# A change to a kernel

A Trainium2 kernel in raw Bass for eight cores. Each change is traced through the code before it is run; then its result is given, and at the end why.

## The inputs

From the reference program:

~~~python
kernel_name = 'mk_seq_preln_d1_jaxref_1024_6810e4'
def setup_inputs(seed: int = 0):
    np.random.seed(seed)
    _w = jnp.asarray
    def _L0_attn_setup():
        import jax, jax.numpy as jnp
        import numpy as np
        D_MODEL = 1024
        N_HEAD = 16
        HEAD_DIM = D_MODEL // N_HEAD
        LN_EPS = 1e-05
        def _split_heads(y, B, T):
            return y.reshape(B, T, N_HEAD, HEAD_DIM).transpose(1, 0, 2, 3)
        def _layernorm(y, gamma, beta):
            mu = jnp.mean(y, axis=-1, keepdims=True)
            var = jnp.mean(jnp.square(y - mu), axis=-1, keepdims=True)
            return (y - mu) * jax.lax.rsqrt(var + LN_EPS) * gamma + beta
        key = jax.random.key(seed)
        ks = jax.random.split(key, 8)
        B, T = (2, 2048)
        s = 1.0 / np.sqrt(D_MODEL)
        x = jax.random.normal(ks[0], (B, T, D_MODEL), dtype=jnp.float32)
        Wq = jax.random.uniform(ks[1], (D_MODEL, D_MODEL), jnp.float32, -s, s)
        Wk = jax.random.uniform(ks[2], (D_MODEL, D_MODEL), jnp.float32, -s, s)
        Wv = jax.random.uniform(ks[3], (D_MODEL, D_MODEL), jnp.float32, -s, s)
        Wg = jax.random.uniform(ks[4], (D_MODEL, D_MODEL), jnp.float32, -s, s)
        Wo = jax.random.uniform(ks[5], (D_MODEL, D_MODEL), jnp.float32, -s, s)
        gamma = jnp.ones((D_MODEL,), jnp.float32)
        beta = jnp.zeros((D_MODEL,), jnp.float32)
        return {'x': x, 'Wq': Wq, 'Wk': Wk, 'Wv': Wv, 'Wg': Wg, 'Wo': Wo, 'gamma': gamma, 'beta': beta}
    _L0_attn_in = _L0_attn_setup()
    def _L0_ffn_setup():
        import jax, jax.numpy as jnp
        import numpy as np
        DIM = 1024
        HIDDEN = 3072
        SCALE = 1.0 / 127.0
        def _dequant(w_int, dtype):
            return w_int.astype(dtype) * jnp.asarray(SCALE, dtype)
        key = jax.random.key(seed)
        k_x, k_g, k_u, k_d = jax.random.split(key, 4)
        x = jax.random.normal(k_x, (4, 2048, DIM), dtype=jnp.float32)
        w_gate = jax.random.randint(k_g, (HIDDEN, DIM), -127, 128, dtype=jnp.int32)
        w_up = jax.random.randint(k_u, (HIDDEN, DIM), -127, 128, dtype=jnp.int32)
        w_down = jax.random.randint(k_d, (DIM, HIDDEN), -127, 128, dtype=jnp.int32)
        return {'x': x, 'w_gate': w_gate, 'w_up': w_up, 'w_down': w_down}
    _L0_ffn_in = _L0_ffn_setup()
    _d = {
        "L0_attn_x": _L0_attn_in["x"],
        "L0_attn_Wq": _L0_attn_in["Wq"],
        "L0_attn_Wk": _L0_attn_in["Wk"],
        "L0_attn_Wv": _L0_attn_in["Wv"],
        "L0_attn_Wg": _L0_attn_in["Wg"],
        "L0_attn_Wo": _L0_attn_in["Wo"],
        "L0_attn_gamma": _L0_attn_in["gamma"],
        "L0_attn_beta": _L0_attn_in["beta"],
        "L0_ffn_w_gate": _L0_ffn_in["w_gate"],
        "L0_ffn_w_up": _L0_ffn_in["w_up"],
        "L0_ffn_w_down": _L0_ffn_in["w_down"],
    }
    _x0 = _d["L0_attn_x"]
    _d["L0_attn_x"] = jax.random.normal(jax.random.fold_in(jax.random.key(seed), 1), (1, 16384, 1024), dtype=_x0.dtype)
    del _x0
    return _d
~~~

## The kernel

This version passes the check below. Parts that the changes do not touch are left out, as marked.

~~~python
import numpy as np
import concourse.bass as bass
import concourse.mybir as mybir
from concourse.bass_utils import run_bass_kernel_spmd
F32 = mybir.dt.float32
BF16 = mybir.dt.bfloat16
I32 = mybir.dt.int32
AF = mybir.ActivationFunctionType
ALU = mybir.AluOpType
NCORES = 8
D = 1024
C = 64
TILE = 128
T_OWN = 2048
WU = 256
T_ALL = T_OWN + WU
HID = 3072
NHC = HID // TILE
SCL = 1.0 / 127.0
EPS = 1e-5
NW = 18
NT = [2, 4, 4, 4, 4]
TB = [0, 2, 6, 10, 14]
NG = 5
V_RING = 7
NS = 6
NKT = 4
F_EARLY = 4
def group_of(w):
    return 0 if w < 2 else 1 + (w - 2) // 4
def place(w):
    return w if w < 2 else (w - 2) % 4
# ... lines 33 to 47 left out
def hidden_order():
    early = [(hc, t4) for t4 in range(3) for hc in range(F_EARLY)]
    late = [(hc, 3) for hc in range(F_EARLY)]
    rest = [(hc, t4) for hc in range(F_EARLY, NHC) for t4 in range(4)]
    return early, late, rest
def order():
    out = []
    tiles = ("G", "V", "K", "Q", "F", "KT")
    def take(queue, n):
        got = []
        while queue and n:
            got.append(queue.pop(0))
            n -= got[-1][0] in tiles
        while queue and queue[0][0] not in tiles and not n:
            got.append(queue.pop(0))
        return got
# ... lines 64 to 67 left out
    for hf in range(2):
# ... lines 69 to 96 left out
    early, late, last = hidden_order()
    for g in range(1, NG):
        if g + 1 < NG:
# ... lines 100 to 102 left out
                for n in range(8):
                    queue.insert(i + 1 + 2 * n, ("x2t", n))
                i = queue.index(("V", NW - 3, 0))
                for n in (8, 9):
                    queue.insert(i + 2 * (n - 8), ("x2t", n))
                queue[i:i] = [("wgu", hc) for hc in range(F_EARLY)]
            counts = [(2, 1, 2, 1, 2)] * 4
        else:
            queue = [("F", hc, t4, k) for hc, t4 in early for k in "gu"]
            counts = [(2, 1, 0, 1, 1), (2, 1, 0, 1, 1), (1, 1, 0, 1, 1), (1, 1, 0, 1, 1)]
        for i in range(4):
            w = TB[g] + i
            n = counts[i]
            out.append(("A", w))
            out += take(queue, n[0])
            out.append(("B", w))
# ... lines 119 to 146 left out
    def __init__(self, sem):
        self.n = {}
        self.last = (sem, 0)
    def saw(self, sem):
        self.n[sem.name] = self.n.get(sem.name, 0) + 1
        self.last = (sem, self.n[sem.name])
def build_program():
    nc = bass.Bass("TRN2", target_bir_lowering=False)
    xs = nc.dram_tensor("xs", [T_ALL, D], F32, kind="ExternalInput")
    wqT = nc.dram_tensor("wqT", [D, D], F32, kind="ExternalInput")
    wkT = nc.dram_tensor("wkT", [D, D], F32, kind="ExternalInput")
    wvT = nc.dram_tensor("wvT", [D, D], F32, kind="ExternalInput")
    wgT = nc.dram_tensor("wgT", [D, D], F32, kind="ExternalInput")
    woT = nc.dram_tensor("woT", [D, D], F32, kind="ExternalInput")
    gamT = nc.dram_tensor("gamT", [TILE, 8], F32, kind="ExternalInput")
    betT = nc.dram_tensor("betT", [TILE, 8], F32, kind="ExternalInput")
    wgi = nc.dram_tensor("wgi", [D, HID], I32, kind="ExternalInput")
    wui = nc.dram_tensor("wui", [D, HID], I32, kind="ExternalInput")
    wdi = nc.dram_tensor("wdi", [HID, D], I32, kind="ExternalInput")
    out = nc.dram_tensor("out", [T_OWN, D], F32, kind="ExternalOutput")
    x2d = nc.dram_tensor("x2d", [T_OWN, D], F32)
    a2d = nc.dram_tensor("a2d", [10 * TILE, D], BF16)
    tri = np.triu(np.ones((C, C), np.float32))
    maskt = nc.inline_tensor(np.tile(tri, (2, 8)), "mask_rep")
# ... lines 171 to 173 left out
    KB = 1024
    BASE = 16512
    def at(name, cols, dtype, kb):
        return nc.alloc_sbuf_tensor_at(name, [TILE, cols], dtype, offset=int(BASE + kb * KB))
# ... lines 178 to 183 left out
    s_q = [at(f"s_q{i}", 4096, BF16, 96 + 8 * i) for i in range(2)]
    s_k = [at(f"s_k{i}", 4096, BF16, 112 + 8 * i) for i in range(2)]
    s_V = [at(f"s_V{i}", D, BF16, 128 + 2 * i) for i in range(V_RING)]
    s_VS = [at(f"s_VS{i}", D, BF16, 142 + 2 * i) for i in range(2)]
    s_km = [at(f"s_km{i}", D, BF16, 146 + 2 * i) for i in range(2)]
    s_x = [at(f"s_x{i}", D, F32, 150 + 4 * i) for i in range(2)]
    s_xn = [at(f"s_xn{i}", D, BF16, 158 + 2 * i) for i in range(2)]
    s_e = [at(f"s_e{i}", 512, F32, 162 + 2 * i) for i in range(2)]
    s_S = [at(f"s_S{i}", 512, BF16, 166 + i) for i in range(4)]
    s_P = [at(f"s_P{i}", D, BF16, 170 + 2 * i) for i in range(2)]
    s_y = [at(f"s_y{i}", D, BF16, 174 + 2 * i) for i in range(2)]
    s_sq = at("s_sq", D, BF16, 178)
    s_h = [at(f"s_h{i}", 512, BF16, 180 + i) for i in range(3)]
    s_ht = at("s_ht", 512, F32, 183)
    s_xr = [at(f"s_xr{i}", D, F32, 185 + 4 * i) for i in range(2)]
    s_a2 = [at(f"s_a2{i}", D, BF16, 193 + 2 * i) for i in range(2)]
    s_mask = at("s_mask", 512, BF16, 197)
    s_bw = at("s_bw", D, BF16, 198)
# ... lines 202 to 204 left out
    c_one = s_c[:, 2 * TILE:2 * TILE + 1]
    s_eps = at("s_eps", 1, F32, 202)
    s_gam = at("s_gam", 8, F32, 201)
    s_bet = at("s_bet", 8, F32, 201.0625)
    s_st = [at(f"s_st{i}", 32, F32, 201.125 + 0.125 * i) for i in range(6)]
# ... lines 210 to 212 left out
    s_x2T = at("s_x2T", 16 * D, BF16, 0)
    s_wgu = [at(f"s_wgu{i}", 2048, BF16, 32 + 4 * i) for i in range(4)]
    s_hff = [at(f"s_hff{i}", 2048, BF16, 48 + 4 * i) for i in range(NHC)]
    s_wd = at("s_wd", NHC * D, BF16, 144)
    s_x2 = [at(f"s_x2{i}", D, F32, 192 + 4 * i) for i in range(2)]
    s_act = [at(f"s_act{i}", 512, F32, 203 + 2 * i) for i in range(2)]
    p_ring = [nc.alloc_psum_tensor(f"p_r{i}", [TILE, 512], F32) for i in range(3)]
    p_b = [nc.alloc_psum_tensor(f"p_b{i}", [TILE, 512], F32) for i in range(2)]
    p_s = [nc.alloc_psum_tensor(f"p_s{i}", [TILE, 512], F32) for i in range(2)]
    p_m = nc.alloc_psum_tensor("p_m", [TILE, 512], F32)
    S = nc.alloc_semaphore
    w_in = {n: S(f"w_{n}") for n in ("wg0", "wg1", "wk", "wv", "wq", "wo", "sq", "c")}
    x_in = [S(f"x_in{i}") for i in range(NS)]
    xt_in = [S(f"xt_in{i}") for i in range(8)]
    kt_in = [S(f"kt_in{i}") for i in range(2)]
    xr_in = [S(f"xr_in{i}") for i in range(2)]
    x2_out = [S(f"x2_out{i}") for i in range(2)]
    a2_out = [S(f"a2_out{i}") for i in range(2)]
    x2t_in = [S(f"x2t_in{i}") for i in range(8)]
    wgu_in = [S(f"wgu_in{i}") for i in range(4)]
    wd_in = S("wd_in")
    rs_in = [S(f"rs_in{i}") for i in range(2)]
    o_out = [S(f"o_out{i}") for i in range(2)]
    pe_g, pe_l, pe_v, pe_k, pe_q = S("pe_g"), S("pe_l"), S("pe_v"), S("pe_k"), S("pe_q")
    pe_wo, pe_qk, pe_st, pe_y = S("pe_wo"), S("pe_qk"), S("pe_st"), S("pe_y")
    pe_t, pe_kt = S("pe_t"), S("pe_kt")
    pe_ys, pe_o, pe_f, pe_d = S("pe_ys"), S("pe_o"), S("pe_f"), S("pe_d")
    a_e, a_S, a_E, a_v, a_sq, a_si = S("a_e"), S("a_S"), S("a_E"), S("a_v"), S("a_sq"), S("a_si")
    a_r1 = S("a_r1")
    a_xn, a_a2, a_m, a_ry = S("a_xn"), S("a_a2"), S("a_m"), S("a_ry")
    v_m, v_s1, v_k, v_q, v_ec = S("v_m"), S("v_s1"), S("v_k"), S("v_q"), S("v_ec")
    v_bw, v_wo, v_mask, v_add, v_h, v_y = S("v_bw"), S("v_wo"), S("v_mask"), S("v_add"), S("v_h"), S("v_y")
    v_xn, v_t, v_km = S("v_xn"), S("v_t"), S("v_km")
    v_ys, v_o, v_s2, v_hff, v_res = S("v_ys"), S("v_o"), S("v_s2"), S("v_hff"), S("v_res")
    g_vs, g_xb, g_gb = S("g_vs"), S("g_xb"), S("g_gb")
    steps = order()
    RING = {"T": 1, "KT": 1, "G": 1, "L": 1, "V": 1, "K": 1, "Q": 1, "F": 1, "D": 1, "C": 2, "wo": 4}
    p_ring = p_ring + p_b + p_s
    bank = {}
    n_ring = 0
    n_banks = 7
    for st in steps:
        if st == ("A", 0):
            n_ring, n_banks = 0, 3
        for i in range(RING.get(st[0], 0)):
            if st[0] == "wo" and i >= 2:
                bank[(*st, i)] = 1 + i
            else:
                bank[(*st, i)] = n_ring % n_banks
                n_ring += 1
    f_at = {}
    for st in steps:
        if st[0] == "F" and st[3] == "g":
            f_at[st[1:3]] = len(f_at)
    n_of = {}
    for st in steps:
        if st[0] == "G":
            n_of[st[1:]] = len(n_of)
    sums = [st[1:] for st in steps if st[0] == "L"]
    assert sums == list(n_of)
    def decays(g):
        return 1 + max(n_of[(TB[g] + i, hf)] for i in range(NT[g]) for hf in range(2))
    def real(w):
        return w - 2
    def turned(w):
        g, wl = group_of(w), place(w)
        return xt_in[4 * (g % 2) + wl], 16 * (g // 2)
    def rows_of(w):
        if w < NS:
            return s_xs[w], x_in[w], 16
        return s_x[w % 2], x_in[w % 2], 16 * ((w - NS) // 2 + 2)
    def attention_over(e):
        e.wait_ge(pe_o, 32)
        e.wait_ge(a_a2, 16)
        e.wait_ge(x2_out[0], 16 * 8)
        e.wait_ge(x2_out[1], 16 * 8)
        for i in range(4, 8):
            e.wait_ge(x2t_in[i], 16 * 2)
    def tensor_program(t):
        busy = [None] * 7
        def ring(key):
            b = bank[key]
            if busy[b] is not None:
                t.wait_ge(*busy[b])
            return b
        for st in steps:
            kind = st[0]
            if kind == "T":
# ... lines 301 to 305 left out
                for q in range(4):
                    mm = t.matmul(p_ring[b][:, TILE * q:TILE * (q + 1)],
                                  s_xn[w % 2][:, 512 * hf + TILE * q:512 * hf + TILE * (q + 1)],
                                  c_id, start=True, stop=True)
                mm.then_inc(pe_t, 1)
                busy[b] = (v_t, 2 * w + hf + 1)
            elif kind == "KT":
# ... lines 313 to 316 left out
                for q in range(4):
                    at_k = 1024 * wl + 512 * hf + TILE * q
                    mm = t.matmul(p_ring[b][:, TILE * q:TILE * (q + 1)], s_k[g % 2][:, at_k:at_k + TILE],
                                  c_id, start=True, stop=True)
                mm.then_inc(pe_kt, 1)
                busy[b] = (v_km, 2 * w + hf + 1)
            elif kind == "G":
# ... lines 324 to 358 left out
            elif kind in ("K", "Q"):
# ... lines 360 to 369 left out
                if kind == "K":
                    mm.then_inc(pe_k, 1)
                    busy[b] = (v_k, 8 * g + p + 1)
                else:
                    mm.then_inc(pe_q, 1)
                    busy[b] = (v_q, 8 * (g - 1) + p + 1)
            elif kind == "wo":
                t.wait_ge(w_in["wo"], 16)
                t.wait_ge(g_gb, 2)
                for i in range(4):
# ... lines 380 to 382 left out
                    for j in range(8):
                        mm = t.matmul(p_ring[b][:], lhs[:, TILE * j:TILE * (j + 1)],
                                      s_wo[:, D * j + 512 * hf:D * j + 512 * (hf + 1)],
                                      start=(j == 0), stop=(j == 7))
                    mm.then_inc(pe_wo, 1)
                    busy[b] = (v_bw, i + 1) if i < 2 else (v_wo, 14 + i - 1)
            elif kind == "A":
                w = st[1]
                g, wl, r = group_of(w), place(w), w - 2
                if w >= 2:
                    t.wait_ge(v_k, 8 * (g + 1))
                    t.wait_ge(v_q, 8 * g)
                    for par in range(2):
                        if r:
                            t.wait_ge(a_sq, 2 * (r - 1) + par + 1)
                            t.wait_ge(v_y, 2 * (r - 1) + par + 1)
                        else:
                            t.wait_ge(*busy[3 + par])
                        for h in range(16):
                            hp, p = h % 2, h // 2
                            rows = slice(64 * hp, 64 * (hp + 1))
                            at_c = 512 * p + TILE * wl + C * par
                            at_k = 1024 * wl + TILE * p + C * par
                            mm = t.matmul(p_b[par][rows, C * p:C * (p + 1)],
                                          s_k[g % 2][rows, at_k:at_k + C],
                                          s_q[g % 2][rows, at_c:at_c + C], start=True, stop=True)
                        mm.then_inc(pe_qk, 1)
                if w < NKT:
                    t.wait_ge(v_km, 2 * (w + 1))
                else:
                    t.wait_ge(kt_in[w % 2], 16 * (w // 2 - NKT // 2 + 1))
                t.wait_ge(a_v, 2 * (w + 1))
                for par in range(2):
                    if w:
                        t.wait_ge(v_add, 2 * (w - 1) + par + 1)
                    elif busy[5 + par] is not None:
                        t.wait_ge(*busy[5 + par])
                    rows = slice(C * par, C * (par + 1))
                    for h in range(16):
                        hp, p = h % 2, h // 2
                        mm = t.matmul(p_s[par][64 * hp:64 * (hp + 1), C * p:C * (p + 1)],
                                      s_km[w % 2][rows, 64 * h:64 * (h + 1)],
                                      s_V[w % V_RING][rows, 64 * h:64 * (h + 1)], start=True, stop=True)
                    mm.then_inc(pe_st, 1)
            elif kind == "B":
                w = st[1]
                g, wl, r = group_of(w), place(w), w - 2
                t.wait_ge(g_vs, 2 * (r + 1))
                for par in range(2):
                    t.wait_ge(v_mask, 2 * r + par + 1)
                    t.wait_ge(v_h, 2 * w + par)
                    s_hc = s_h[(2 * w + par) % 3]
                    for h in range(16):
                        hp, p = h % 2, h // 2
                        rows = slice(64 * hp, 64 * (hp + 1))
                        out_ap = p_b[par][rows, C * p:C * (p + 1)]
                        s_v = s_V[w % V_RING] if hp == par else s_VS[w % 2]
                        t.matmul(out_ap, s_v[rows, 64 * h:64 * (h + 1)],
                                 s_P[w % 2][rows, 512 * par + C * p:512 * par + C * (p + 1)],
                                 start=True, stop=False)
                        at_c = 512 * p + TILE * wl + C * par
                        mm = t.matmul(out_ap, s_hc[rows, 64 * p:64 * (p + 1)],
                                      s_q[g % 2][rows, at_c:at_c + C], start=False, stop=True)
                    mm.then_inc(pe_y, 1)
            elif kind == "C":
                w = st[1]
                r = w - 2
                t.wait_ge(v_y, 2 * (r + 1))
                if r >= 8:
                    t.wait_ge(v_ys, r - 7)
                c0 = 2 * (r % 8)
                for j in range(8):
                    t.matmul(p_m[:, c0:c0 + 1], s_y[w % 2][:, TILE * j:TILE * (j + 1)], c_one,
                             start=(j == 0), stop=(j == 7))
                t.wait_ge(a_sq, 2 * (r + 1))
                for j in range(8):
                    mm = t.matmul(p_m[:, c0 + 1:c0 + 2], s_sq[:, TILE * j:TILE * (j + 1)], c_one,
                                  start=(j == 0), stop=(j == 7))
                mm.then_inc(pe_ys, 1)
                if r == 0:
                    t.wait_ge(v_wo, 16)
                for hf in range(2):
                    b = ring((*st, hf))
                    for j in range(8):
                        mm = t.matmul(p_ring[b][:], s_y[w % 2][:, TILE * j:TILE * (j + 1)],
                                      s_wo[:, D * j + 512 * hf:D * j + 512 * (hf + 1)],
                                      start=(j == 0), stop=(j == 7))
                    mm.then_inc(pe_o, 1)
                    busy[b] = (v_o, 2 * r + hf + 1)
            elif kind == "F":
                hc, t4, what = st[1:]
# ... lines 474 to 481 left out
                for j in range(8):
                    mm = t.matmul(p_ring[b][:], s_wgu[hc % 4][:, at_w + TILE * j:at_w + TILE * (j + 1)],
                                  s_x2T[:, 4096 * t4 + 512 * j:4096 * t4 + 512 * (j + 1)],
                                  start=(j == 0), stop=(j == 7))
                mm.then_inc(pe_f, 1)
                busy[b] = (a_si, i + 1) if what == "g" else (v_hff, i + 1)
            elif kind == "D":
# ... lines 489 to 493 left out
                for hc in range(NHC):
                    mm = t.matmul(p_ring[b][:], s_hff[hc][:, TILE * ts:TILE * (ts + 1)],
                                  s_wd[:, D * hc + 512 * hf:D * hc + 512 * (hf + 1)],
                                  start=(hc == 0), stop=(hc == NHC - 1))
                mm.then_inc(pe_d, 1)
                busy[b] = (v_res, 2 * ts + hf + 1)
    def vector_program(v):
        own = Own(v_m)
        def moments(src, st, sem):
            for hf in range(2):
                v.bn_stats(st[:, 6 * hf:6 * hf + 6], src[:, 512 * hf:512 * (hf + 1)]).then_inc(v_m, 1)
                own.saw(v_m)
            v.wait_ge(*own.last)
            v.bn_aggr(st[:, 12:14], st[:, 0:12]).then_inc(v_m, 1)
            own.saw(v_m)
            v.wait_ge(*own.last)
            v.tensor_scalar(st[:, 15:16], st[:, 12:13], -1.0, None, ALU.mult).then_inc(sem, 1)
            own.saw(sem)
# ... lines 512 to 515 left out
        for st in steps:
# ... lines 517 to 584 left out
            elif kind == "wm":
                j = st[1]
                for hf in range(2):
                    v.wait_ge(pe_wo, 3 + hf)
                    part = s_wo[:, D * j + 512 * hf:D * j + 512 * (hf + 1)]
                    v.scalar_tensor_tensor(part, part, s_gam[:, j:j + 1], p_ring[bank[("wo", 2 + hf)]][:],
                                           ALU.mult, ALU.subtract).then_inc(v_wo, 1)
                    own.saw(v_wo)
            elif kind == "A":
                w = st[1]
                g, wl, r = group_of(w), place(w), w - 2
                if w >= 2:
                    for par in range(2):
                        v.wait_ge(pe_qk, 2 * r + par + 1)
                        v.tensor_tensor(s_P[w % 2][:, 512 * par:512 * (par + 1)], p_b[par][:],
                                        s_mask[:], ALU.mult).then_inc(v_mask, 1)
                        own.saw(v_mask)
                for par in range(2):
                    ci = 2 * w + par
                    v.wait_ge(pe_st, ci + 1)
                    v.wait_ge(*((v_h, ci) if ci else own.last))
                    v.tensor_tensor(s_ht[:], p_s[par][:], s_h[ci % 3][:], ALU.add).then_inc(v_add, 1)
                    own.saw(v_add)
                    v.wait_ge(*own.last)
                    e0 = 8 * (2 * wl + par)
                    v.tensor_tensor(
                        s_h[(ci + 1) % 3][:].rearrange("p (q o) -> p q o", o=C),
                        s_ht[:].rearrange("p (q o) -> p q o", o=C),
                        s_ec[g % 2][:, e0:e0 + 8].unsqueeze(2).broadcast_to([TILE, 8, C]),
                        ALU.mult).then_inc(v_h, 1)
                    own.saw(v_h)
            elif kind == "B":
                w = st[1]
                r = w - 2
                if r >= 2:
                    v.wait_ge(pe_o, 2 * (r - 1))
                for par in range(2):
                    v.wait_ge(pe_y, 2 * r + par + 1)
                    v.tensor_copy(
                        s_y[w % 2][:].rearrange("p (q c o) -> p q c o", q=8, o=C)[:, :, par, :],
                        p_b[par][:].rearrange("p (q o) -> p q o", o=C)).then_inc(v_y, 1)
                    own.saw(v_y)
            elif kind == "C":
                w = st[1]
                r = w - 2
                sm = s_st[2 + w % 2]
                c0 = 2 * (r % 8)
                v.wait_ge(pe_ys, r + 1)
                if r >= 2:
                    v.wait_ge(v_o, 2 * (r - 1))
                v.tensor_scalar(sm[:, 0:2], p_m[:, c0:c0 + 2], 1.0 / D, None, ALU.mult).then_inc(v_m, 1)
                own.saw(v_m)
                v.wait_ge(*own.last)
                v.scalar_tensor_tensor(sm[:, 2:3], sm[:, 0:1], sm[:, 0:1], sm[:, 1:2],
                                       ALU.mult, ALU.subtract).then_inc(v_ys, 1)
                own.saw(v_ys)
                v.wait_ge(a_ry, r + 1)
                v.wait_ge(g_xb, r + 1)
                for hf in range(2):
                    v.wait_ge(pe_o, 2 * r + hf + 1)
                    half = s_xr[w % 2][:, 512 * hf:512 * (hf + 1)]
                    v.scalar_tensor_tensor(half, p_ring[bank[(*st, hf)]][:], sm[:, 4:5], half,
                                           ALU.mult, ALU.add).then_inc(v_o, 1)
                    own.saw(v_o)
            elif kind == "ln2":
                w = st[1]
                r = w - 2
                v.wait_ge(v_o, 2 * (r + 1))
                if r >= 2:
                    v.wait_ge(a_a2, r - 1)
                moments(s_xr[w % 2], s_st[4 + w % 2], v_s2)
            elif kind == "F" and st[3] == "u":
                hc, t4 = st[1:3]
                i = f_at[(hc, t4)]
                v.wait_ge(pe_f, 2 * (i + 1))
                v.wait_ge(a_si, i + 1)
                if hc == F_EARLY and t4 == 0:
                    attention_over(v)
                v.scalar_tensor_tensor(s_hff[hc][:, 512 * t4:512 * (t4 + 1)], p_ring[bank[(*st, 0)]][:],
                                       SCL * SCL, s_act[i % 2][:], ALU.mult, ALU.mult).then_inc(v_hff, 1)
                own.saw(v_hff)
            elif kind == "D":
                ts, hf = st[1:]
                v.wait_ge(pe_d, 2 * ts + hf + 1)
                v.wait_ge(rs_in[ts % 2], 16 * (ts // 2 + 1))
                half = s_x2[ts % 2][:, 512 * hf:512 * (hf + 1)]
                v.tensor_tensor(half, p_ring[bank[(*st, 0)]][:], half, ALU.add).then_inc(v_res, 1)
                own.saw(v_res)
    def scalar_program(s):
        own = Own(a_m)
        def roots(sm, sem):
            s.activation(sm[:, 16:17], sm[:, 13:14], AF.Ln, bias=s_eps[:]).then_inc(a_m, 1)
            own.saw(a_m)
            s.wait_ge(*own.last)
            s.activation(sm[:, 14:15], sm[:, 16:17], AF.Exp, scale=-0.5).then_inc(sem, 1)
            own.saw(sem)
        def normed(dst, src, sm, free, sem):
            roots(sm, a_m)
            s.wait_ge(*own.last)
            s.activation(sm[:, 17:18], sm[:, 15:16], AF.Copy, scale=sm[:, 14:15]).then_inc(a_m, 1)
            own.saw(a_m)
            s.wait_ge(*own.last)
            if free is not None:
                s.wait_ge(*free)
            s.activation(dst[:], src[:], AF.Identity, scale=sm[:, 14:15], bias=sm[:, 17:18]).then_inc(sem, 1)
            own.saw(sem)
        s.wait_ge(v_m, 2)
        s.activation(s_st[5][:, 16:17], s_eps[:], AF.Ln).then_inc(a_m, 1)
        own.saw(a_m)
        for st in steps:
            kind = st[0]
            if kind == "G":
                n = n_of[st[1:]]
                s.wait_ge(pe_g, n + 1)
                if n >= 2:
                    s.wait_ge(a_S, n - 1)
                s.activation(s_e[n % 2][:], p_ring[bank[(*st, 0)]][:], AF.Exp, scale=-1.0).then_inc(a_e, 1)
                s.wait_ge(a_e, n + 1)
                if n >= 4:
                    s.wait_ge(pe_l, n - 3)
                s.activation(s_S[n % 4][:], s_e[n % 2][:], AF.Ln, bias=1.0).then_inc(a_S, 1)
            elif kind == "ln1" and st[1] < NS:
                w = st[1]
                s.wait_ge(v_s1, w + 1)
                roots(s_st[w % 2], a_r1)
            elif kind == "n1" and st[1] >= NS:
                w = st[1]
                s.wait_ge(v_s1, w + 1)
                free = (pe_t, 2 * (w - 1)) if w < NS + 2 else turned(w - 2)
                normed(s_xn[w % 2], s_x[w % 2], s_st[w % 2], free, a_xn)
            elif kind == "C":
                r = st[1] - 2
                sm = s_st[2 + r % 2]
                s.wait_ge(v_ys, r + 1)
                s.activation(sm[:, 3:4], sm[:, 2:3], AF.Ln, scale=-1.0, bias=s_eps[:]).then_inc(a_m, 1)
                own.saw(a_m)
                s.wait_ge(*own.last)
                s.activation(sm[:, 4:5], sm[:, 3:4], AF.Exp, scale=-0.5).then_inc(a_ry, 1)
                own.saw(a_ry)
            elif kind == "n2":
                w = st[1]
                r = w - 2
                s.wait_ge(v_s2, r + 1)
                if r < 2:
                    free = None
# ... lines 730 to 734 left out
            elif kind == "L":
                w, hf = st[1:]
                g, wl = group_of(w), place(w)
                s.wait_ge(pe_l, n_of[(w, hf)] + 1)
                if g >= 2 and wl == 0 and hf == 0:
                    if g > 2:
                        s.wait_ge(pe_y, 2 * real(TB[g - 1]))
                    else:
                        s.wait_ge(pe_st, 4)
                cum = p_ring[bank[(*st, 0)]][:]
                s.activation(
                    s_q[g % 2][:].rearrange("p (q t) -> p q t", q=8)[:, 4 * hf:4 * hf + 4, TILE * wl:TILE * (wl + 1)],
                    cum.rearrange("p (q t) -> p q t", q=4), AF.Exp, scale=-1.0).then_inc(a_E, 1)
                at_w = 1024 * wl + 512 * hf
                s.activation(s_k[g % 2][:, at_w:at_w + 512], cum, AF.Exp, scale=1.0).then_inc(a_E, 1)
            elif kind == "V":
                w, hf = st[1:]
                s.wait_ge(pe_v, 2 * w + hf + 1)
                if w >= V_RING and hf == 0:
                    s.wait_ge(pe_st, 2 * (w - V_RING + 1))
                    if w - V_RING >= 2:
                        s.wait_ge(pe_y, 2 * (real(w - V_RING) + 1))
                        s.wait_ge(g_vs, 2 * (real(w - V_RING) + 1))
                s.activation(s_V[w % V_RING][:, 512 * hf:512 * (hf + 1)], p_ring[bank[(*st, 0)]][:],
                             AF.Copy).then_inc(a_v, 1)
            elif kind == "B":
                w = st[1]
                r = w - 2
                if r:
                    s.wait_ge(pe_ys, r)
                for par in range(2):
                    s.wait_ge(v_y, 2 * r + par + 1)
                    s.activation(
                        s_sq[:].rearrange("p (q c o) -> p q c o", q=8, o=C)[:, :, par, :],
                        p_b[par][:].rearrange("p (q o) -> p q o", o=C), AF.Square).then_inc(a_sq, 1)
            elif kind == "F" and st[3] == "g":
                hc, t4 = st[1:3]
                i = f_at[(hc, t4)]
                s.wait_ge(pe_f, 2 * i + 1)
                if i >= 2:
                    s.wait_ge(v_hff, i - 1)
                s.activation(s_act[i % 2][:], p_ring[bank[(*st, 0)]][:], AF.Silu, scale=SCL).then_inc(a_si, 1)
    def sync_program(sy):
        def load_x(w):
            x, sem, n = rows_of(w)
            if w >= NS:
                sy.wait_ge(*((v_xn, w - NS + 1) if w < NS + 2 else (a_xn, w - NS - 1)))
            sy.dma_start(out=x[:], in_=xs.ap()[TILE * w:TILE * (w + 1), :]).then_inc(sem, 16)
        def turn_k(w):
            g, wl = group_of(w), place(w)
            sy.wait_ge(v_k, 8 * (g + 1))
            if w >= 2:
                sy.wait_ge(pe_st, 2 * (w - 1))
            sy.dma_start(
                out=s_km[w % 2][:].rearrange("p (q c) -> p q c", c=TILE),
                in_=s_k[g % 2][:, 1024 * wl:1024 * (wl + 1)],
                transpose=True).then_inc(kt_in[w % 2], 16)
        load_x(0)
        load_x(1)
        for st in steps:
# ... lines 795 to 797 left out
            elif kind == "n1" and st[1] >= NS:
# ... lines 799 to 801 left out
                if g >= 2:
                    sy.wait_ge(pe_v, 2 * TB[g - 1])
                    sy.wait_ge(pe_k, 8 * (g - 1))
                sy.dma_start(
                    out=s_xT[g % 2][:].rearrange("p (j q c) -> p j q c", j=8, q=4)[:, :, wl, :],
                    in_=s_xn[w % 2][:].rearrange("p (j c) -> p j c", j=8),
                    transpose=True).then_inc(turned(w)[0], 16)
                if w + 2 < NW:
                    load_x(w + 2)
            elif kind == "B":
                if st[1] + 2 < NW:
                    turn_k(st[1] + 2)
            elif kind == "xr":
                w = st[1]
                r = w - 2
                if r < 2:
                    sy.wait_ge(v_xn, w + 1)
# ... lines 819 to 822 left out
            elif kind == "ln2":
                w = st[1]
                r = w - 2
                sy.wait_ge(v_o, 2 * (r + 1))
                sy.dma_start(out=x2d.ap()[TILE * r:TILE * (r + 1), :], in_=s_xr[w % 2][:]).then_inc(x2_out[w % 2], 16)
            elif kind == "n2":
# ... lines 829 to 833 left out
                else:
                    sy.wait_ge(pe_k, 8 * NG)
                    sy.dma_start(
                        out=s_x2T[:].rearrange("p (s j q c) -> p s j q c", s=4, j=8, q=4)[:, r // 4, :, r % 4, :],
                        in_=s_a2[w % 2][:].rearrange("p (j c) -> p j c", j=8),
                        transpose=True).then_inc(x2t_in[2 * (r // 4) + r % 2], 16)
            elif kind == "x2t":
                r = st[1]
# ... lines 842 to 868 left out
    def gpsimd_program(g_):
        def load_w(s_w, w, sem):
            g_.dma_start(out=s_w[:].rearrange("p (i e) -> p i e", i=8),
                         in_=w.ap().rearrange("(i p) e -> p i e", p=TILE)).then_inc(sem, 16)
        g_.dma_start(out=s_c[:], in_=sqt.ap()).then_inc(w_in["sq"], 16)
        for hf in range(2):
            g_.dma_start(
# ... lines 876 to 878 left out
            if hf == 0:
                for w in range(2, NS):
                    g_.dma_start(out=s_xs[w][:], in_=xs.ap()[TILE * w:TILE * (w + 1), :]).then_inc(x_in[w], 16)
        g_.dma_start(out=s_mask[:], in_=maskt.ap()).then_inc(w_in["c"], 16)
        g_.dma_start(out=s_gam[:], in_=gamT.ap()).then_inc(w_in["c"], 16)
        g_.dma_start(out=s_bet[:], in_=betT.ap()).then_inc(w_in["c"], 16)
        load_w(s_wk, wkT, w_in["wk"])
        load_w(s_wv, wvT, w_in["wv"])
        load_w(s_wq, wqT, w_in["wq"])
        load_w(s_wo, woT, w_in["wo"])
        own = Own(g_vs)
        def swap_v(w):
            r = w - 2
            g_.wait_ge(a_v, 2 * (w + 1))
            if r >= 2:
                g_.wait_ge(pe_y, 2 * (r - 1))
            for par in range(2):
                if own.last[1]:
                    g_.wait_ge(*own.last)
                g_.tensor_copy(s_VS[w % 2][64 * par:64 * (par + 1), :],
                               s_V[w % V_RING][64 * (1 - par):64 * (2 - par), :]).then_inc(g_vs, 1)
                own.saw(g_vs)
        g_.wait_ge(w_in["c"], 16 * 3)
        g_.wait_ge(w_in["sq"], 16)
        g_.wait_ge(v_xn, NS - 1)
        for buf, col, sc in ((s_gb, s_gam, 1.0 / D), (s_bb, s_bet, 1.0)):
            for j in range(8):
# ... lines 906 to 909 left out
        for st in steps:
# ... lines 911 to 915 left out
            elif kind == "xr":
                w = st[1]
                r = w - 2
                g_.wait_ge(xr_in[w % 2], 16 * (r // 2 + 1))
                if r == 0:
                    g_.wait_ge(v_bw, 2)
                if own.last[1]:
                    g_.wait_ge(*own.last)
                g_.tensor_tensor(s_xr[w % 2][:], s_xr[w % 2][:], s_bw[:], ALU.add).then_inc(g_xb, 1)
                own.saw(g_xb)
            elif kind == "wgu":
# ... lines 927 to 947 left out
        def _(t):
            tensor_program(t)
        @block.vector
        def _(v):
            vector_program(v)
        @block.scalar
        def _(s):
            scalar_program(s)
        @block.sync
        def _(sy):
            sync_program(sy)
        @block.gpsimd
        def _(g_):
            gpsimd_program(g_)
# ... lines 962 to 986 left out
def kernel(**inputs):
    in_maps = _shard_inputs(inputs)
    nc = build_program()
    res = run_bass_kernel_spmd(nc, in_maps, core_ids=list(range(NCORES)))
    outs = [np.asarray(res.results[c]["out"]) for c in range(NCORES)]
    full = np.concatenate(outs, axis=0).reshape(1, 16384, D)
    return full.astype(np.float32)
~~~

## The check

Each version is built for the chip and then run in the instruction-level simulator with its race detector on. The run must end, and the outputs must be finite and agree with the reference within bounds. A version can fail by a data race, a semaphore race, a deadlock, NaN or inf, wrong values, a read of memory that it has not written, or a refusal by the build. The simulator fills memory that was never written with NaN and refuses most reads of bytes that still belong to an earlier tile. The race detector takes semaphore waits and drains, with what follows from them, as order. Queue order serves between TensorE's matmuls and transposes, except in the row-tile case below; on another engine it does not order a compute instruction's write after an earlier compute instruction's read, whatever the distance. It also counts as data races, when nothing orders them, two engines on one PSUM bank and 32-partition quadrant, reads included; two matmuls from different row tiles of one tiling mode into one bank and quadrant; and two Pool instructions in which different Q7 cores both read or both write the same 16 partitions, the cores being counted from each operand's start partition. A wait on an engine's compute instruction covers its earlier compute instructions. Most reads of SBUF or PSUM bytes last written under another tensor's name are refused, padding included.

## Change 1, to the kernel above

~~~diff
--- before.py
+++ after.py
@@ -106,10 +106,10 @@
                 for n in (8, 9):
                     queue.insert(i + 2 * (n - 8), ("x2t", n))
                 queue[i:i] = [("wgu", hc) for hc in range(F_EARLY)]
-            counts = [(2, 1, 2, 1, 2)] * 4
+            counts = [(2, 2, 2, 1, 1)] * 4
         else:
             queue = [("F", hc, t4, k) for hc, t4 in early for k in "gu"]
-            counts = [(2, 1, 0, 1, 1), (2, 1, 0, 1, 1), (1, 1, 0, 1, 1), (1, 1, 0, 1, 1)]
+            counts = [(2, 4, 0, 0, 0)] * 4
         for i in range(4):
             w = TB[g] + i
             n = counts[i]
@@ -191,8 +191,8 @@
     s_e = [at(f"s_e{i}", 512, F32, 162 + 2 * i) for i in range(2)]
     s_S = [at(f"s_S{i}", 512, BF16, 166 + i) for i in range(4)]
     s_P = [at(f"s_P{i}", D, BF16, 170 + 2 * i) for i in range(2)]
-    s_y = [at(f"s_y{i}", D, BF16, 174 + 2 * i) for i in range(2)]
-    s_sq = at("s_sq", D, BF16, 178)
+    s_y = at("s_y", D, BF16, 174)
+    s_yT = at("s_yT", D, BF16, 176)
     s_h = [at(f"s_h{i}", 512, BF16, 180 + i) for i in range(3)]
     s_ht = at("s_ht", 512, F32, 183)
     s_xr = [at(f"s_xr{i}", D, F32, 185 + 4 * i) for i in range(2)]
@@ -216,14 +216,14 @@
     s_wd = at("s_wd", NHC * D, BF16, 144)
     s_x2 = [at(f"s_x2{i}", D, F32, 192 + 4 * i) for i in range(2)]
     s_act = [at(f"s_act{i}", 512, F32, 203 + 2 * i) for i in range(2)]
-    p_ring = [nc.alloc_psum_tensor(f"p_r{i}", [TILE, 512], F32) for i in range(3)]
+    p_ring = [nc.alloc_psum_tensor(f"p_r{i}", [TILE, 512], F32) for i in range(4)]
     p_b = [nc.alloc_psum_tensor(f"p_b{i}", [TILE, 512], F32) for i in range(2)]
     p_s = [nc.alloc_psum_tensor(f"p_s{i}", [TILE, 512], F32) for i in range(2)]
-    p_m = nc.alloc_psum_tensor("p_m", [TILE, 512], F32)
     S = nc.alloc_semaphore
     w_in = {n: S(f"w_{n}") for n in ("wg0", "wg1", "wk", "wv", "wq", "wo", "sq", "c")}
     x_in = [S(f"x_in{i}") for i in range(NS)]
     xt_in = [S(f"xt_in{i}") for i in range(8)]
+    yt_in = S("yt_in")
     kt_in = [S(f"kt_in{i}") for i in range(2)]
     xr_in = [S(f"xr_in{i}") for i in range(2)]
     x2_out = [S(f"x2_out{i}") for i in range(2)]
@@ -236,13 +236,14 @@
     pe_g, pe_l, pe_v, pe_k, pe_q = S("pe_g"), S("pe_l"), S("pe_v"), S("pe_k"), S("pe_q")
     pe_wo, pe_qk, pe_st, pe_y = S("pe_wo"), S("pe_qk"), S("pe_st"), S("pe_y")
     pe_t, pe_kt = S("pe_t"), S("pe_kt")
-    pe_ys, pe_o, pe_f, pe_d = S("pe_ys"), S("pe_o"), S("pe_f"), S("pe_d")
-    a_e, a_S, a_E, a_v, a_sq, a_si = S("a_e"), S("a_S"), S("a_E"), S("a_v"), S("a_sq"), S("a_si")
+    pe_o, pe_f, pe_d = S("pe_o"), S("pe_f"), S("pe_d")
+    a_e, a_S, a_E, a_v, a_y, a_si = S("a_e"), S("a_S"), S("a_E"), S("a_v"), S("a_y"), S("a_si")
     a_r1 = S("a_r1")
     a_xn, a_a2, a_m, a_ry = S("a_xn"), S("a_a2"), S("a_m"), S("a_ry")
     v_m, v_s1, v_k, v_q, v_ec = S("v_m"), S("v_s1"), S("v_k"), S("v_q"), S("v_ec")
-    v_bw, v_wo, v_mask, v_add, v_h, v_y = S("v_bw"), S("v_wo"), S("v_mask"), S("v_add"), S("v_h"), S("v_y")
+    v_bw, v_wo, v_mask, v_add, v_h = S("v_bw"), S("v_wo"), S("v_mask"), S("v_add"), S("v_h")
     v_xn, v_t, v_km = S("v_xn"), S("v_t"), S("v_km")
+    v_yv = S("v_yv")
     v_ys, v_o, v_s2, v_hff, v_res = S("v_ys"), S("v_o"), S("v_s2"), S("v_hff"), S("v_res")
     g_vs, g_xb, g_gb = S("g_vs"), S("g_xb"), S("g_gb")
     steps = order()
@@ -250,13 +251,13 @@
     p_ring = p_ring + p_b + p_s
     bank = {}
     n_ring = 0
-    n_banks = 7
+    n_banks = 8
     for st in steps:
         if st == ("A", 0):
-            n_ring, n_banks = 0, 3
+            n_ring, n_banks = 0, 4
         for i in range(RING.get(st[0], 0)):
             if st[0] == "wo" and i >= 2:
-                bank[(*st, i)] = 1 + i
+                bank[(*st, i)] = 2 + i
             else:
                 bank[(*st, i)] = n_ring % n_banks
                 n_ring += 1
@@ -289,7 +290,7 @@
         for i in range(4, 8):
             e.wait_ge(x2t_in[i], 16 * 2)
     def tensor_program(t):
-        busy = [None] * 7
+        busy = [None] * 8
         def ring(key):
             b = bank[key]
             if busy[b] is not None:
@@ -394,10 +395,10 @@
                     t.wait_ge(v_q, 8 * g)
                     for par in range(2):
                         if r:
-                            t.wait_ge(a_sq, 2 * (r - 1) + par + 1)
-                            t.wait_ge(v_y, 2 * (r - 1) + par + 1)
+                            t.wait_ge(a_y, 2 * (r - 1) + par + 1)
+                            t.wait_ge(v_ys, 2 * (r - 1) + par + 1)
                         else:
-                            t.wait_ge(*busy[3 + par])
+                            t.wait_ge(*busy[4 + par])
                         for h in range(16):
                             hp, p = h % 2, h // 2
                             rows = slice(64 * hp, 64 * (hp + 1))
@@ -415,8 +416,8 @@
                 for par in range(2):
                     if w:
                         t.wait_ge(v_add, 2 * (w - 1) + par + 1)
-                    elif busy[5 + par] is not None:
-                        t.wait_ge(*busy[5 + par])
+                    elif busy[6 + par] is not None:
+                        t.wait_ge(*busy[6 + par])
                     rows = slice(C * par, C * (par + 1))
                     for h in range(16):
                         hp, p = h % 2, h // 2
@@ -428,43 +429,32 @@
                 w = st[1]
                 g, wl, r = group_of(w), place(w), w - 2
                 t.wait_ge(g_vs, 2 * (r + 1))
-                for par in range(2):
-                    t.wait_ge(v_mask, 2 * r + par + 1)
-                    t.wait_ge(v_h, 2 * w + par)
-                    s_hc = s_h[(2 * w + par) % 3]
-                    for h in range(16):
+                t.wait_ge(v_mask, 2 * (r + 1))
+                t.wait_ge(v_h, 2 * w + 1)
+                for hf in range(2):
+                    for h in range(8 * hf, 8 * (hf + 1)):
                         hp, p = h % 2, h // 2
                         rows = slice(64 * hp, 64 * (hp + 1))
-                        out_ap = p_b[par][rows, C * p:C * (p + 1)]
-                        s_v = s_V[w % V_RING] if hp == par else s_VS[w % 2]
-                        t.matmul(out_ap, s_v[rows, 64 * h:64 * (h + 1)],
-                                 s_P[w % 2][rows, 512 * par + C * p:512 * par + C * (p + 1)],
-                                 start=True, stop=False)
-                        at_c = 512 * p + TILE * wl + C * par
-                        mm = t.matmul(out_ap, s_hc[rows, 64 * p:64 * (p + 1)],
-                                      s_q[g % 2][rows, at_c:at_c + C], start=False, stop=True)
+                        for par in range(2):
+                            out_ap = p_b[hf][64 * par:64 * (par + 1), C * (h % 8):C * (h % 8 + 1)]
+                            s_v = s_V[w % V_RING] if hp == par else s_VS[w % 2]
+                            t.matmul(out_ap, s_P[w % 2][rows, 512 * par + C * p:512 * par + C * (p + 1)],
+                                     s_v[rows, 64 * h:64 * (h + 1)], start=True, stop=False)
+                            at_c = 512 * p + TILE * wl + C * par
+                            mm = t.matmul(out_ap, s_q[g % 2][rows, at_c:at_c + C],
+                                          s_h[(2 * w + par) % 3][rows, 64 * p:64 * (p + 1)],
+                                          start=False, stop=True)
                     mm.then_inc(pe_y, 1)
             elif kind == "C":
                 w = st[1]
                 r = w - 2
-                t.wait_ge(v_y, 2 * (r + 1))
-                if r >= 8:
-                    t.wait_ge(v_ys, r - 7)
-                c0 = 2 * (r % 8)
-                for j in range(8):
-                    t.matmul(p_m[:, c0:c0 + 1], s_y[w % 2][:, TILE * j:TILE * (j + 1)], c_one,
-                             start=(j == 0), stop=(j == 7))
-                t.wait_ge(a_sq, 2 * (r + 1))
-                for j in range(8):
-                    mm = t.matmul(p_m[:, c0 + 1:c0 + 2], s_sq[:, TILE * j:TILE * (j + 1)], c_one,
-                                  start=(j == 0), stop=(j == 7))
-                mm.then_inc(pe_ys, 1)
+                t.wait_ge(yt_in, 16 * (r + 1))
                 if r == 0:
                     t.wait_ge(v_wo, 16)
                 for hf in range(2):
                     b = ring((*st, hf))
                     for j in range(8):
-                        mm = t.matmul(p_ring[b][:], s_y[w % 2][:, TILE * j:TILE * (j + 1)],
+                        mm = t.matmul(p_ring[b][:], s_yT[:, TILE * j:TILE * (j + 1)],
                                       s_wo[:, D * j + 512 * hf:D * j + 512 * (hf + 1)],
                                       start=(j == 0), stop=(j == 7))
                     mm.then_inc(pe_o, 1)
@@ -616,34 +606,26 @@
             elif kind == "B":
                 w = st[1]
                 r = w - 2
+                sm = s_st[2 + w % 2]
                 if r >= 2:
-                    v.wait_ge(pe_o, 2 * (r - 1))
-                for par in range(2):
-                    v.wait_ge(pe_y, 2 * r + par + 1)
-                    v.tensor_copy(
-                        s_y[w % 2][:].rearrange("p (q c o) -> p q c o", q=8, o=C)[:, :, par, :],
-                        p_b[par][:].rearrange("p (q o) -> p q o", o=C)).then_inc(v_y, 1)
-                    own.saw(v_y)
+                    v.wait_ge(v_o, 2 * (r - 1))
+                for hf in range(2):
+                    v.wait_ge(a_y, 2 * r + hf + 1)
+                    v.bn_stats(sm[:, 6 * hf:6 * hf + 6], p_b[hf][:]).then_inc(v_ys, 1)
+                    own.saw(v_ys)
+                v.wait_ge(*own.last)
+                v.bn_aggr(sm[:, 12:14], sm[:, 0:12]).then_inc(v_yv, 1)
+                own.saw(v_yv)
             elif kind == "C":
                 w = st[1]
                 r = w - 2
                 sm = s_st[2 + w % 2]
-                c0 = 2 * (r % 8)
-                v.wait_ge(pe_ys, r + 1)
-                if r >= 2:
-                    v.wait_ge(v_o, 2 * (r - 1))
-                v.tensor_scalar(sm[:, 0:2], p_m[:, c0:c0 + 2], 1.0 / D, None, ALU.mult).then_inc(v_m, 1)
-                own.saw(v_m)
-                v.wait_ge(*own.last)
-                v.scalar_tensor_tensor(sm[:, 2:3], sm[:, 0:1], sm[:, 0:1], sm[:, 1:2],
-                                       ALU.mult, ALU.subtract).then_inc(v_ys, 1)
-                own.saw(v_ys)
                 v.wait_ge(a_ry, r + 1)
                 v.wait_ge(g_xb, r + 1)
                 for hf in range(2):
                     v.wait_ge(pe_o, 2 * r + hf + 1)
                     half = s_xr[w % 2][:, 512 * hf:512 * (hf + 1)]
-                    v.scalar_tensor_tensor(half, p_ring[bank[(*st, hf)]][:], sm[:, 4:5], half,
+                    v.scalar_tensor_tensor(half, p_ring[bank[(*st, hf)]][:], sm[:, 14:15], half,
                                            ALU.mult, ALU.add).then_inc(v_o, 1)
                     own.saw(v_o)
             elif kind == "ln2":
@@ -712,15 +694,6 @@
                 s.wait_ge(v_s1, w + 1)
                 free = (pe_t, 2 * (w - 1)) if w < NS + 2 else turned(w - 2)
                 normed(s_xn[w % 2], s_x[w % 2], s_st[w % 2], free, a_xn)
-            elif kind == "C":
-                r = st[1] - 2
-                sm = s_st[2 + r % 2]
-                s.wait_ge(v_ys, r + 1)
-                s.activation(sm[:, 3:4], sm[:, 2:3], AF.Ln, scale=-1.0, bias=s_eps[:]).then_inc(a_m, 1)
-                own.saw(a_m)
-                s.wait_ge(*own.last)
-                s.activation(sm[:, 4:5], sm[:, 3:4], AF.Exp, scale=-0.5).then_inc(a_ry, 1)
-                own.saw(a_ry)
             elif kind == "n2":
                 w = st[1]
                 r = w - 2
@@ -761,12 +734,12 @@
                 w = st[1]
                 r = w - 2
                 if r:
-                    s.wait_ge(pe_ys, r)
-                for par in range(2):
-                    s.wait_ge(v_y, 2 * r + par + 1)
-                    s.activation(
-                        s_sq[:].rearrange("p (q c o) -> p q c o", q=8, o=C)[:, :, par, :],
-                        p_b[par][:].rearrange("p (q o) -> p q o", o=C), AF.Square).then_inc(a_sq, 1)
+                    s.wait_ge(yt_in, 16 * r)
+                for hf in range(2):
+                    s.wait_ge(pe_y, 2 * r + hf + 1)
+                    s.activation(s_y[:, 512 * hf:512 * (hf + 1)], p_b[hf][:], AF.Copy).then_inc(a_y, 1)
+                s.wait_ge(v_yv, r + 1)
+                roots(s_st[2 + w % 2], a_ry)
             elif kind == "F" and st[3] == "g":
                 hc, t4 = st[1:3]
                 i = f_at[(hc, t4)]
@@ -809,6 +782,12 @@
                 if w + 2 < NW:
                     load_x(w + 2)
             elif kind == "B":
+                r = st[1] - 2
+                sy.wait_ge(a_y, 2 * (r + 1))
+                if r:
+                    sy.wait_ge(pe_o, 2 * r)
+                sy.dma_start(out=s_yT[:].rearrange("p (q c) -> p q c", c=TILE), in_=s_y[:],
+                             transpose=True).then_inc(yt_in, 16)
                 if st[1] + 2 < NW:
                     turn_k(st[1] + 2)
             elif kind == "xr":
~~~

### Trace

1. Hunks in order.
 - `counts`: becomes `(2, 2, 2, 1, 1)` for projection groups and `(2, 4, 0, 0, 0)` for the last group; this moves queue items between slots of a window.
 - SBUF: `s_y` becomes one 2 KiB buffer at 174, `s_yT` is new at 176, `s_sq` (178) is gone.
 - PSUM: `p_ring` has 4 tiles, `p_m` is gone.
 - Semaphores: `yt_in`, `a_y`, `v_yv` are new; `pe_ys`, `a_sq`, `v_y` are gone; `v_ys` now counts two per window.
 - Banks: `n_banks` 8, then 4 from `("A", 0)`; `wo` halves 2 and 3 sit at `2 + i`; `busy` has 8 entries, indexed 4+par and 6+par.
 - Tensor A: waits renamed. Tensor B: operands swapped, output `p_b[hf][64*par..., C*(h%8)...]`. Tensor C: the moment matmuls are removed and `s_yT` is the stationary operand.
 - Vector B: `bn_stats`/`bn_aggr` from PSUM. Vector C: uses `sm[:, 14:15]`.
 - Scalar: C is removed; B copies PSUM to `s_y` and calls `roots`.
 - Sync B: a transposing DMA from `s_y` to `s_yT`.

2. Counts. The last-group queue holds 12 early (hc, t4) pairs times "g" and "u", which is 24 F steps. The new counts take 6 in each of 4 windows, again 24. The old ones took 5+5+4+4 = 18. Projection windows keep a sum of 8. Where the items and C steps fall within a window is in lines left out of `order`, so their placement cannot be traced.

3. PSUM space and indices. 4+2+2 = 8 tiles of 512 fp32, one bank each: 8 banks, exactly full. `p_ring + p_b + p_s` puts `p_b` at 4, 5 and `p_s` at 6, 7. `wo` i=2, 3 gives 4, 5, which is `p_b`, and `busy[4 + par]`, `busy[6 + par]` match. The renumbering is consistent.

4. SBUF. `s_y` covers 174 to 176, `s_yT` 176 to 178, and `s_h` begins at 180. The later `s_wd` covers 144 to 168 and `s_x2` begins at 192, so neither reaches the new buffer.

5. Tensor A, r=1 (w=3). Does the score matmul overwrite `p_b` before its readers finish? It waits `a_y >= 2*0+par+1` and `v_ys >= 2*0+par+1`. Those are the scalar copy and the `bn_stats` of bank par from window 2. Both readers are covered. At r=0 `busy[4 + par]` serves the earlier ring use.

6. Tensor B against the mask reads: `t.wait_ge(v_mask, 2 * (r + 1))` covers both masks, so both `p_b` banks have been read before either is rewritten. `t.wait_ge(v_h, 2 * w + 1)` covers state index 2w+1, since state ci needs v_h >= ci. Closed by those two waits.

7. Tensor B values. For h, par the first product is P.T @ V with keys on `rows` and queries in the columns of P: output queries by head dims. `s_v` is `s_V` when hp == par, otherwise the swapped copy, as before. The second adds q.T @ state on the same `rows`. The column `C*(h%8)` in bank hf = h//8 gives flat column 64h after `s_y[:, 512*hf...]`. The arithmetic is right.

8. Tensor B array tiles. Which row tile feeds which bank and quadrants? Contraction partitions are `rows = slice(64 * hp, 64 * (hp + 1))`, K=64, so row tile 0 for even h and 64 for odd h. M is 64 and the output starts at partition 64*par, so the column tile is 64*par. Hand run, hf=0:
 - h=0, par=0: row tile 0, `p_b[0][0:64, 0:64]`.
 - h=0, par=1: row tile 0, `p_b[0][64:128, 0:64]`.
 - h=1, par=0: row tile 64, `p_b[0][0:64, 64:128]`.
 - h=1, par=1: row tile 64, `p_b[0][64:128, 64:128]`.
 - h=7, last: row tile 64, columns 448 to 511, both halves.
 Thus h=0 and h=1 write the same bank and the same quadrants 0 and 1 from different row tiles of the 64 by 64 mode. The columns are disjoint, but the Trainium skill says of PSUM that different row tiles may not access one bank at the same time, and measures two such TensorE writes in one bank and quadrant as a collision, with software left to order them.

9. Does anything order them? Between h=0 and h=1 the loop contains only `t.matmul` calls. The only increment is `mm.then_inc(pe_y, 1)` after all eight heads, and TensorE waits on nothing within the loop. Queue order does not serve across row tiles.

10. Did the old form have the same pairing? Old output was `p_b[par][rows, ...]` with the same `rows` as contraction: row tile 0 wrote only partitions 0 to 63 and row tile 64 only 64 to 127. Distinct quadrants, hence no conflict. The score matmuls still do that. The state matmuls use row tile 64*par with bank `p_s[par]`, one row tile per bank. So only the new B matmuls break the separation; step 8 stands as a fault from w=2 on.

11. `has_written`: each start is followed at once in program order by its partner on the same columns and row tile. A later start clears bits of groups already finished. In queue order the sums would be right; the fault is the unordered pair.

12. Scalar and vector B. Scalar copies bank hf after pe_y 2r+hf+1; vector waits `a_y` 2r+hf+1 before `bn_stats`, so the two engines do not meet on a bank. `bn_stats` writes 0:12, `bn_aggr` writes 12:14 after a wait, `roots` waits `v_yv` and reads 13, writing 16 and 14. For reuse at r>=2, `v_o >= 2*(r-1)` covers the reads of column 14 in r-2. Vector C waits `a_ry >= r+1` before reading 14.

13. Transposed copy. Sync waits `a_y >= 2(r+1)` and, for r>0, `pe_o >= 2r` before overwriting `s_yT`. Scalar waits `yt_in >= 16r` before rewriting `s_y`. One transpose is in flight on `yt_in` at a time. All printed transposes issue from sync, one stream. bf16, 128 partitions: legal.

14. Hang. C now depends on sync, whose B step next issues `turn_k(w+2)` waiting `v_k`. The yT transpose of the same window goes first. For w+1 it sits behind that wait; whether K items precede C(w+1) on TensorE depends on unprinted lines of `order`. No cycle is shown.

15. Weighing. The unordered writes from two row tiles into one bank and quadrant occur in every B from the first, on any schedule, and the check names that pair as a data race. The possible hang in step 14 is unproved and would come later. The forecast is a data race at the first B, between the matmuls of h=0 and h=1 into `p_b[0]`.

Verdict before the run: it fails with a data race (chance of passing: 5 in 100).

### Result

The version failed with a data race.

~~~text
PsumBankConflict: PSUM bank conflict (core 0): PE WRITE(p_b0) and the earlier PE WRITE(p_b0) both use PSUM bank 4, partitions 0-31, and nothing orders them: the earlier instruction is PE instruction #690 and engine PE is only synchronized with PE instructions through #656. PSUM collision: two Tensor Engine matmuls from different row tiles (stationary operands at SBUF partitions 0 and 64, tiling mode 64x64) write the same PSUM bank quadrant (partitions 0-63 and 0-63) without ordering. The PE array runs different row tiles of one tiling mode concurrently; on trn2 this is NRT error 1004 (PSUM_COLLISION) at 4 or more fp32 columns per matmul and silently wrong sums at 1-2 columns.
Prior Instruction I-975 :  PE Matmult out=[dt.float32@p_b0_set:[[512, 64], [1, 64]]] in=[dt.bfloat16@s_h1_80_set:[[512, 64], [1, 64]], dt.bfloat16@s_q1_51_set:[[4096, 64], [1, 64]]] start_tensor_calc=False stop_tensor_calc=True tile_size=(64, 64) tile_position=(0, 0) 
Current Instruction I-978 :  PE Matmult out=[dt.float32@p_b0_set+64:[[512, 64], [1, 64]]] in=[dt.bfloat16@s_VS0_61_set+65600:[[1024, 64], [1, 64]], dt.bfloat16@s_P0_75_set+65536:[[1024, 64], [1, 64]]] start_tensor_calc=True stop_tensor_calc=False tile_size=(64, 64) tile_position=(64, 0) 
  Fi
~~~

## Trying a fix

Step 8 found this fault. I-975 is the state product of h=0, par=0 at tile_position (0, 0); I-978, at `p_b0` plus 64, is the value product of h=1, par=0 at (64, 0). The earlier one is #690, and PE is synchronized only through #656.

~~~diff
--- before.py
+++ after.py
@@ -433,9 +433,9 @@
                 t.wait_ge(v_h, 2 * w + 1)
                 for hf in range(2):
-                    for h in range(8 * hf, 8 * (hf + 1)):
+                    for h in range(hf, 16, 2):
                         hp, p = h % 2, h // 2
                         rows = slice(64 * hp, 64 * (hp + 1))
                         for par in range(2):
-                            out_ap = p_b[hf][64 * par:64 * (par + 1), C * (h % 8):C * (h % 8 + 1)]
+                            out_ap = p_b[hf][64 * par:64 * (par + 1), C * p:C * (p + 1)]
                             s_v = s_V[w % V_RING] if hp == par else s_VS[w % 2]
                             t.matmul(out_ap, s_P[w % 2][rows, 512 * par + C * p:512 * par + C * (p + 1)],
@@ -738,5 +738,7 @@
                 for hf in range(2):
                     s.wait_ge(pe_y, 2 * r + hf + 1)
-                    s.activation(s_y[:, 512 * hf:512 * (hf + 1)], p_b[hf][:], AF.Copy).then_inc(a_y, 1)
+                    s.activation(
+                        s_y[:].rearrange("p (q o c) -> p q o c", q=8, o=2)[:, :, hf, :],
+                        p_b[hf][:].rearrange("p (q c) -> p q c", q=8), AF.Copy).then_inc(a_y, 1)
                 s.wait_ge(v_yv, r + 1)
                 roots(s_st[2 + w % 2], a_ry)
~~~

Even heads, row tile 0, now fill only `p_b[0]`, and odd heads, row tile 64, only `p_b[1]`. The copy puts head 2q+hf back at column 64*(2q+hf), so `s_wo` still matches; the moments ignore head order. Waits, counts and space stay. Scores reach each bank after its copy and statistics. What remains is the risk of the left-out `order` lines: six F steps a window and the new sync transpose could wait in a cycle. A pass is likelier. Chance of passing: 83 in 100.

The patched version passed the check.

The run confirms that the sorting of heads by row tile removes the race and that no hidden fault or hang shows in the simulator; the patched version was not run on a chip. The patch cures the fault and adds no wait. It gives up the alternation of row tiles between neighbouring heads and the contiguous copy into `s_y`. The forecast's risk rested on left-out lines of `order`.

## Why change 1 failed

The Trainium skill on PSUM decides the case: two row tiles of one tiling mode may not write one bank and quadrant unordered; disjoint columns do not help, and queue order does not serve. The original kernel wrote `p_b[par][rows, ...]`, so the two row tiles kept to different quadrants. The hazard is real on a chip: the skill measures error 1004 at four or more fp32 columns (this kernel on a chip: not run).

The trace in hindsight. Step 8 decided it; steps 9 and 10 closed the escape routes.

Step 4 is false: "`s_wd` covers 144 to 168". `NHC` is 3072/128 = 24, so 24 × 1024 × 2 bytes is 48 KiB and `s_wd` covers 144 to 192. It does reach `s_y` and `s_yT`. What holds the `s_wd` load back is in left-out lines; `attention_over` with `pe_o` at 32 would cover those readers. The patched version keeps these addresses and passed.

Steps 2 and 14 rested on left-out lines of `order`. The hang doubted in step 14 is settled in the simulator: the patched version keeps that sync order and ends.

To carry over. When matmul operands are swapped so that the output partitions no longer follow the contraction partitions, list row tile, bank and quadrant for all matmuls that nothing orders, neighbours or not, and check that no bank quadrant is written from two row tiles of one tiling mode without synchronization between them.
